# Four-stage residual block: recurrence, product-key lookup, quantised attention, routed experts

A Trainium2 kernel in raw Bass, and a series of changes to it. Each change is traced through the code, then its result is given.

Four stages run in sequence over 2048 tokens, each made of blocks in which every engine has its own instruction stream and only counting semaphores order them. In attention, a loop of 8 head pairs runs 32 units per pair: the tensor engine fills the two halves of `psS`, the vector engine copies them to `scores` with row maxima in `row`, the scalar engine takes exponentials, and transposes through `psP` feed the product in `psO`. The pool engine loads `qh`, `kh` and `sq[:, 0]` for each pair. In the expert stage, 32 trips each handle two experts over four 512-token blocks: up projections go to `psU`, `hidden` feeds down projections into the two one-bank halves of `psD`, and the vector engine adds them into `resid`. Weight slots `w_up` and `w_down` are refilled by DMA once `used0` or `used1` shows the slot is free.

## The inputs

The reference program's inputs, by name, type and shape:

~~~text
x: float32 [16, 128, 256]
ctx_2048: float32 [16, 128, 256]
L0_xattn_time_decay: float32 [256]
L0_xattn_time_first: float32 [256]
L0_ffn_Wq: float32 [256, 512]
L0_ffn_keys: float32 [4, 128, 2, 64]
L0_ffn_e_down: float32 [2048, 256]
L0_ffn_e_up: float32 [2048, 256]
L1_xattn_Wq: float32 [256, 256]
L1_xattn_bq: float32 [256]
L1_xattn_Wkv: float32 [256, 512]
L1_xattn_bkv: float32 [512]
L1_xattn_Wp: float32 [256, 256]
L1_xattn_bp: float32 [256]
L1_ffn_gate_w: float32 [60, 256]
L1_ffn_shared_gate_w: float32 [1, 256]
L1_ffn_w13: float32 [60, 352, 256]
L1_ffn_w2: float32 [60, 256, 176]
L1_ffn_se_gate_up_w: float32 [1408, 256]
L1_ffn_se_down_w: float32 [256, 704]
~~~

## The kernel

This version passes the check below. Parts that the changes do not touch are left out, as marked.

~~~python
import concourse.bass as bass
from concourse import mybir
from contextlib import ExitStack
F32 = mybir.dt.float32
BF16 = mybir.dt.bfloat16
U32 = mybir.dt.uint32
ALU = mybir.AluOpType
ACT = mybir.ActivationFunctionType
AX = mybir.AxisListType
P = 128
BATCH, SEQ, DIM = 16, 128, 256
TILES = BATCH * SEQ // P
TOKENS = TILES * P
CH = DIM // P
EPS = 1e-5
ROUND = 12582912.0
BLK = 512
BLKS = TOKENS // BLK
PK_HEADS, PK_KEYS, PK_TOP, PK_DK = 4, 128, 8, 64
PK_EXPERTS = 2048
PK_ROWS = PK_EXPERTS // P
HEADS, HD = 16, 16
LN255 = 5.541263545158426
MOE, INTER, SH_INTER, MOE_TOP = 60, 176, 704, 4
SHARED = SH_INTER // INTER
EXPERTS = MOE + SHARED
REST = INTER - P
UPCOLS = 2 * P + 64 + REST
def counter(engine, semaphore):
    count = [0]
    def link(instruction):
        instruction.then_inc(semaphore, 1)
        count[0] += 1
        engine.wait_ge(semaphore, count[0])
# ... lines 35 to 49 left out
def norm_std(nc, act, work, var_ready, std_ready):
    act.wait_ge(var_ready, 1)
    nc.scalar.activation(work[:, 1, :], work[:, 0, :], ACT.Sqrt).then_inc(std_ready, 1)
# ... lines 53 to 64 left out
def stage_recurrence(nc, ctx, sem, sb, ps, g):
# ... lines 66 to 85 left out
    with nc.Block() as block:
        @block.sync
        def _(sp):
            sp.dma_start(resid[:, :, :], g["x"].rearrange("(i p) d -> p i d", p=P)).then_inc(g["x_in"], 16)
            sp.dma_start(par[:, 0, :], g["td"]).then_inc(par_in, 16)
            sp.dma_start(par[:, 1, :], g["tf"]).then_inc(par_in, 16)
            sp.dma_start(ctxT[:, :, :], g["ctxT_d"].rearrange("(c p) t -> p c t", p=P)).then_inc(g["ctx_in"], 16)
        @block.gpsimd
        def _(pool):
            nc.gpsimd.memset(ident[:, :], 0.0).then_inc(pool_ms, 1)
            pool.wait_ge(pool_ms, 1)
            nc.gpsimd.affine_select(out=ident[:, :], in_=ident[:, :], compare_op=ALU.not_equal, fill=1.0,
                                    base=0, pattern=[[-1, P]], channel_multiplier=1).then_inc(g["ident_ready"], 1)
            pool.wait_ge(par_ready, 1)
            for c in range(CH):
                if c:
                    pool.wait_ge(scans_done, 2 * c)
                nc.gpsimd.memset(decay[:, :], 1.0).then_inc(pool_ms, 1)
                pool.wait_ge(pool_ms, 3 * c + 2)
                nc.gpsimd.tensor_scalar(decay[:, :], decay[:, :], par[:, 5, c:c + 1], None, ALU.mult).then_inc(pool_ms, 1)
                pool.wait_ge(pool_ms, 3 * c + 3)
                nc.gpsimd.memset(decay[:, :].rearrange("p (b t) -> p b t", t=SEQ)[:, :, 0], 0.0).then_inc(pool_ms, 1)
                pool.wait_ge(pool_ms, 3 * c + 4)
                pool.sem_inc(decay_ready, 1)
                pool.wait_ge(ev_ready, c + 1)
                if c:
                    pool.wait_ge(num_done, c)
                nc.gpsimd.tensor_scalar(cur_v[:, :], ev[:, c, :], par[:, 7, c:c + 1], None, ALU.mult)
                nc.gpsimd.tensor_scalar(cur_k[:, :], ek[:, c, :], par[:, 7, c:c + 1], None, ALU.mult).then_inc(cur_ready, 1)
        @block.scalar
        def _(act):
            norm_std(nc, act, work, var_ready, std_ready)
            act.wait_ge(par_in, 32)
            nc.scalar.activation(par[:, 4, :], par[:, 0, :], ACT.Exp).then_inc(achain, 1)
            act.wait_ge(achain, 1)
            nc.scalar.activation(par[:, 5, :], par[:, 4, :], ACT.Exp, scale=-1.0)
            act.wait_ge(m_ready, 1)
            nc.scalar.activation(par[:, 6, :], par[:, 2, :], ACT.Exp, scale=-1.0)
            nc.scalar.activation(par[:, 7, :], par[:, 3, :], ACT.Exp).then_inc(par_ready, 1)
            for i in range(TILES):
                act.wait_ge(transposed, i + 1)
                nc.scalar.activation(ek[:, :, i * P:(i + 1) * P],
                                     psT[:, i % 2, 0:DIM].rearrange("p (c t) -> p c t", c=CH),
                                     ACT.Exp).then_inc(evacuated, 1)
# ... lines 130 to 163 left out
        def _(pe):
            pe.wait_ge(g["ident_ready"], 1)
            for i in range(TILES):
                transpose_tile(nc, pe, i, xn, psT, ident, normed, transposed, evacuated)
            pe.wait_ge(num_done, CH)
            for i in range(TILES):
                if i >= 2:
                    pe.wait_ge(y_added, i - 1)
                for c in range(CH):
                    last = nc.tensor.transpose(psY[:, i % 2, c * P:(c + 1) * P], yT[:, c, i * P:(i + 1) * P], ident[:, :])
                last.then_inc(y_back, 1)
def stage_product_keys(nc, ctx, sem, sb, ps, g):
# ... lines 176 to 178 left out
    PICKS = PK_HEADS * PK_TOP
    TPG = P // PICKS
    GROUPS = TOKENS // TPG
    GPT = P // TPG
    HALF = GPT // 2
# ... lines 184 to 191 left out
    def first(name, shape, dtype=F32):
        return choice.enter_context(nc.sbuf_tensor(name, shape, dtype))
# ... lines 194 to 207 left out
    scratch = nc.dram_tensor("pk_scratch", (3, TOKENS, PICKS), F32, kind="Internal").ap()
    s = {n: sem("b_" + n) for n in (
        "var std normed transposed evacuated chain w_in wide_in mix_ready mix_copied scored scores_used "
        "packed_ready packed_out rows_in rows_tr groups_ready iotas col_ready row_ready spread down_done act_ready hid_ready "
        "hid_used out_done added pool_chain act_used").split()}
    sc = ctx.enter_context(ExitStack())
    psT = sc.enter_context(nc.psum_tensor("b_psT", [P, 2, BLK], F32))
    psS = sc.enter_context(nc.psum_tensor("b_psS", [P, 2, G8 * PK_KEYS], F32))
    with nc.Block() as block:
        @block.sync
        def _(sp):
            sp.dma_start(wqT[:, :, :], g["pk_wqT_d"].rearrange("(q p) c -> p q c", p=PK_DK)).then_inc(s["w_in"], 16)
            sp.dma_start(keysT[:, :, :], g["pk_keysT_d"].rearrange("(q p) k -> p q k", p=PK_DK)).then_inc(s["w_in"], 16)
            sp.dma_start(downT[:, :, :], g["pk_downT_d"].rearrange("(c p) e -> p c e", p=P)).then_inc(s["wide_in"], 16)
            sp.dma_start(up[:, :, :], g["pk_up_d"].rearrange("(r p) c -> p r c", p=P)).then_inc(s["wide_in"], 16)
        @block.gpsimd
        def _(pool):
            for table, pattern in ((iota8, [[1, PK_TOP]]), (iota128, [[1, P]])):
                nc.gpsimd.iota(table[:, :], pattern, base=0, channel_multiplier=0,
                               allow_small_or_imprecise_dtypes=True).then_inc(s["iotas"], 1)
            nc.gpsimd.iota(rowtab[:, :, :], [[1, PK_ROWS], [0, TPG]], base=0, channel_multiplier=0,
                           allow_small_or_imprecise_dtypes=True).then_inc(s["pool_chain"], 1)
            pool.wait_ge(s["pool_chain"], 1)
            nc.gpsimd.affine_select(out=rowtab[:, :, :], in_=rowtab[:, :, :], compare_op=ALU.is_ge, fill=-1.0,
                                    base=0, pattern=[[0, PK_ROWS], [-PICKS, TPG]], channel_multiplier=1).then_inc(s["pool_chain"], 1)
            pool.wait_ge(s["pool_chain"], 2)
            nc.gpsimd.affine_select(out=rowtab[:, :, :], in_=rowtab[:, :, :], compare_op=ALU.is_ge, fill=-1.0,
                                    base=PICKS - 1, pattern=[[0, PK_ROWS], [PICKS, TPG]], channel_multiplier=-1).then_inc(s["iotas"], 1)
        @block.scalar
        def _(act):
            norm_std(nc, act, work, s["var"], s["std"])
            act.wait_ge(s["mix_ready"], 1)
            for c in range(CH):
                last = nc.scalar.activation(mix[:, c, :], psS[:, c, :], ACT.Copy)
            last.then_inc(s["mix_copied"], 1)
            for i in range(TILES):
                act.wait_ge(s["transposed"], i + 1)
                nc.scalar.activation(xnT[:, :, i * P:(i + 1) * P],
                                     psT[:, i % 2, 0:DIM].rearrange("p (c t) -> p c t", c=CH),
                                     ACT.Copy).then_inc(s["evacuated"], 1)
        @block.vector
        def _(dve):
# ... lines 250 to 253 left out
            for i in range(TILES):
                if i + 2 < TILES:
                    norm_tile(nc, dve, i + 2, resid, xn, mv, work, s["normed"], s["transposed"])
                dve.wait_ge(s["scored"], i + 1)
                part = psS[:, i % 2, :].rearrange("p (g k) -> p g k", g=G8)
                tv = top_v[:, i % 2, :, :]
# ... lines 260 to 303 left out
        def _(pe):
            pe.wait_ge(s["w_in"], 32)
            for c in range(CH):
                for q in range(G8):
                    last = nc.tensor.matmul(psS[:, c, q * PK_KEYS:(q + 1) * PK_KEYS], wqT[:, q, c * P:(c + 1) * P],
                                            keysT[:, q, :], start=True, stop=True)
            last.then_inc(s["mix_ready"], 1)
            for i in range(TILES + 1):
                if i < TILES:
                    transpose_tile(nc, pe, i, xn, psT, ident, s["normed"], s["transposed"], s["evacuated"])
                if i == 0:
                    pe.wait_ge(s["mix_copied"], 1)
                    continue
                j = i - 1
                pe.wait_ge(s["evacuated"], j + 1)
                if j >= 2:
                    pe.wait_ge(s["scores_used"], j - 1)
                for n in range(2):
                    for c in range(CH):
                        last = nc.tensor.matmul(psS[:, j % 2, n * BLK:(n + 1) * BLK], xnT[:, c, j * P:(j + 1) * P],
                                                mix[:, c, n * BLK:(n + 1) * BLK], start=(c == 0), stop=(c == CH - 1))
                last.then_inc(s["scored"], 1)
    choice.close()
    rows = sb("pk_rows", [P, 3, GROUPS // P, P])
# ... lines 328 to 334 left out
    psR = sc.enter_context(nc.psum_tensor("b_psR", [P, BLK], F32))
    psD = sc.enter_context(nc.psum_tensor("b_psD", [P, 2, BLK], F32))
    psG = sc.enter_context(nc.psum_tensor("b_psG", [P, GPT, PK_ROWS, TPG], F32))
    psO = sc.enter_context(nc.psum_tensor("b_psO", [P, BLK], F32))
    with nc.Block() as block:
        @block.sync
        def _(sp):
            sp.wait_ge(s["packed_ready"], 1)
            for v in range(3):
                sp.dma_start(scratch[v].rearrange("(i p) k -> p i k", p=P), packed[:, v, :, :]).then_inc(s["packed_out"], 16)
            sp.wait_ge(s["packed_out"], 48)
            for v in range(3):
                sp.dma_start(rows[:, v, :, :],
                             scratch[v].rearrange("(j p t) k -> p j (t k)", p=P, t=TPG)).then_inc(s["rows_in"], 16)
        @block.vector
        def _(dve):
# ... lines 351 to 368 left out
            for i in range(TILES):
# ... lines 370 to 374 left out
                if i:
                    dve.wait_ge(s["out_done"], i)
                off = i * P % BLK
                for r in range(PK_ROWS):
                    last = nc.vector.tensor_tensor(hid[:, r, :].rearrange("p (g t) -> p g t", t=TPG), psG[:, :, r, :],
                                                   act_d[:, r, off:off + P].rearrange("p (g t) -> p g t", t=TPG), ALU.mult)
                last.then_inc(s["hid_ready"], 1)
                dve.wait_ge(s["out_done"], i + 1)
                nc.vector.tensor_tensor(resid[:, i, :], psO[:, 0:DIM], resid[:, i, :], ALU.add).then_inc(s["added"], 1)
        @block.gpsimd
        def _(pool):
            pool.wait_ge(s["groups_ready"], 3)
            for n in range(2 * TILES):
                if n >= 2:
                    pool.wait_ge(s["spread"], n - 1)
                g0 = n * HALF
                for k in range(HALF):
                    last = nc.gpsimd.tensor_scalar(colhot[:, n % 2, k, :], iota128[:, :], groups[:, 1, g0 + k:g0 + k + 1], None,
                                                   ALU.is_equal)
                last.then_inc(s["col_ready"], 1)
        @block.scalar
        def _(act):
            for n in range(BLKS * PK_ROWS):
                blk, r = n // PK_ROWS, n % PK_ROWS
                act.wait_ge(s["down_done"], n + 1)
                if r == 0 and blk:
                    act.wait_ge(s["hid_ready"], blk * BLK // P)
                nc.scalar.activation(act_d[:, r, :], psD[:, n % 2, :], ACT.Silu).then_inc(s["act_ready"], 1)
        @block.tensor
        def _(pe):
# ... lines 405 to 412 left out
            for i in range(TILES):
# ... lines 414 to 433 left out
                if i:
                    pe.wait_ge(s["added"], i)
                for r in range(PK_ROWS):
                    last = nc.tensor.matmul(psO[:, 0:DIM], hid[:, r, :], up[:, r, :], start=(r == 0), stop=(r == PK_ROWS - 1))
                last.then_inc(s["out_done"], 1)
    sc.close()
def stage_attention(nc, ctx, sem, sb, ps, g):
    resid, ctxT, xnT, ident, xn = g["resid"], g["ctxT"], g["xnT"], g["ident"], g["xn"]
    stats, mv, work = g["stats"], g["mv"], g["work"]
    PAIRS = HEADS // 2
    K3 = 3 * HD
    PADDED = 64
    identb = sb("c_identb", [P, P], BF16)
    qT = sb("c_qT", [P, PAIRS, TOKENS], BF16)
    kT = sb("c_kT", [P, PAIRS, TOKENS], BF16)
    values = sb("c_values", [P, TILES, DIM], BF16)
    heads_out = sb("c_heads_out", [P, TILES, DIM])
    wp = sb("c_wp", [P, CH, DIM])
    bp = sb("c_bp", [P, DIM])
    v_scale = sb("c_v_scale", [P, CH, 3])
    q_scale = sb("c_q_scale", [P, HEADS, TILES])
    scratch = ctx.enter_context(ExitStack())
    def first(name, shape, dtype=F32):
        return scratch.enter_context(nc.sbuf_tensor(name, shape, dtype))
    wq = first("c_wq", [P, CH, DIM])
    wkv = first("c_wkv", [P, CH, 2 * DIM])
    bq = first("c_bq", [P, 2 * DIM])
    bv = first("c_bv", [P, CH])
    vT = first("c_vT", [P, CH, TOKENS])
    v_int = first("c_v_int", [P, CH, TOKENS], BF16)
    qk = first("c_qk", [P, 2, 2, HEADS, HD])
    amax = first("c_amax", [P, 2, 3, 2, HEADS])
    khat = first("c_khat", [P, 3, HEADS, HD])
    qrows = first("c_qrows", [P, 2, HEADS, PADDED], BF16)
    krows = first("c_krows", [P, 2, HEADS, PADDED], BF16)
    s = {n: sem("c_" + n) for n in (
        "var std normed transposed evacuated chain w_in late_in projected v_mm v_copied v_ready v_tr v_back "
        "rows_ready rows_tr rows_back consts pool_chain qk_free q_loaded scale_neg scored s_taken bias_ready exp_done "
        "rounded p_tr p_back pv_done normalised bchain inverted o_tr o_back out_done added wp_ready scale_ready").split()}
    sc = ctx.enter_context(ExitStack())
    psT = sc.enter_context(nc.psum_tensor("c_psT", [P, 2, BLK], F32))
    psQ = sc.enter_context(nc.psum_tensor("c_psQ", [P, 2, BLK], F32))
    psV = sc.enter_context(nc.psum_tensor("c_psV", [P, 2, BLK], F32))
    psR = sc.enter_context(nc.psum_tensor("c_psR", [P, 2, PAIRS, P], BF16))
    with nc.Block() as block:
        @block.sync
        def _(sp):
            sp.dma_start(wkv[:, :, :], g["wkv_d"].rearrange("(c p) n -> p c n", p=P)).then_inc(s["w_in"], 16)
            sp.dma_start(bv[:, :], g["bv_d"]).then_inc(s["w_in"], 16)
            sp.dma_start(wq[:, :, :], g["wq_d"].rearrange("(c p) n -> p c n", p=P)).then_inc(s["w_in"], 16)
            sp.dma_start(bq[:, 0:DIM], g["bq_d"].to_broadcast([P, DIM])).then_inc(s["w_in"], 16)
            sp.dma_start(bq[:, DIM:], g["bkv_d"][:, 0:DIM].to_broadcast([P, DIM])).then_inc(s["w_in"], 16)
            sp.dma_start(bp[:, :], g["bp_d"].to_broadcast([P, DIM])).then_inc(s["late_in"], 16)
            sp.dma_start(wp[:, :, :], g["wp_d"].rearrange("(c p) n -> p c n", p=P)).then_inc(s["late_in"], 16)
        @block.gpsimd
        def _(pool):
            nc.gpsimd.tensor_copy(identb[:, :], ident[:, :])
            nc.gpsimd.memset(qrows[:, :, :, :], 0.0)
            nc.gpsimd.memset(krows[:, :, :, :], 0.0).then_inc(s["consts"], 1)
        def store_rows(i, act):
            for n, dst in ((2 * i, qT), (2 * i + 1, kT)):
                act.wait_ge(s["rows_tr"], n + 1)
                nc.scalar.activation(dst[:, :, i * P:(i + 1) * P], psR[:, n % 2, :, :], ACT.Copy).then_inc(s["rows_back"], 1)
        @block.scalar
        def _(act):
            act.wait_ge(s["w_in"], 80)
            for n in range(CH * BLKS):
                c, b = n // BLKS, n % BLKS
                act.wait_ge(s["v_mm"], n + 1)
                nc.scalar.activation(vT[:, c, b * BLK:(b + 1) * BLK], psV[:, n % 2, :], ACT.Identity,
                                     bias=bv[:, c:c + 1]).then_inc(s["v_copied"], 1)
            norm_std(nc, act, work, s["var"], s["std"])
            for i in range(TILES):
                act.wait_ge(s["transposed"], i + 1)
                nc.scalar.activation(xnT[:, :, i * P:(i + 1) * P],
                                     psT[:, i % 2, 0:DIM].rearrange("p (c t) -> p c t", c=CH),
                                     ACT.Copy).then_inc(s["evacuated"], 1)
                if i:
                    store_rows(i - 1, act)
            store_rows(TILES - 1, act)
        @block.vector
        def _(dve):
# ... lines 516 to 534 left out
            for i in range(TILES):
# ... lines 536 to 557 left out
                for part in range(3):
                    kp = krows[:, u, :, part * HD:(part + 1) * HD]
                    copy = nc.vector.tensor_copy(kp, khat[:, part, :, :])
                    if part == 2:
                        copy.then_inc(s["rows_ready"], 1)
                    else:
                        link(copy)
                        link(nc.vector.tensor_tensor(khat[:, part + 1, :, :], khat[:, part, :, :], kp, ALU.subtract))
# ... lines 566 to 606 left out
                    pe.wait_ge(s["v_back"], i - 1)
                for c in range(CH):
                    last = nc.tensor.transpose(psV[:, i % 2, 0:P].bitcast(BF16)[:, c * P:(c + 1) * P],
                                               v_int[:, c, i * P:(i + 1) * P], identb[:, :])
                last.then_inc(s["v_tr"], 1)
    sc.close()
    scratch.close()
    qh = sb("c_qh", [P, TOKENS], BF16)
    kh = sb("c_kh", [P, TOKENS], BF16)
    sq = sb("c_sq", [P, 2, TILES, 2])
    scores = sb("c_scores", [P, 2, TOKENS])
    exps = sb("c_exps", [P, 2, TOKENS])
    probs = sb("c_probs", [P, 2, TOKENS], BF16)
    probsT = sb("c_probsT", [P, 2, TILES, P], BF16)
    row = sb("c_row", [P, 4, 6])
    UNITS = 2 * TILES
    HALFW = TOKENS // 2
    TR, PV = 2, 3
    sc = ctx.enter_context(ExitStack())
    psS = sc.enter_context(nc.psum_tensor("c_psS", [P, 2, HALFW], F32))
    psP = sc.enter_context(nc.psum_tensor("c_psP", [P, TILES, P], BF16))
    psO = sc.enter_context(nc.psum_tensor("c_psO", [P, 2, BLK], F32))
    with nc.Block() as block:
        @block.tensor
        def _(pe):
            with pe.Fori(0, PAIRS) as p:
                base = p * UNITS
                pe.wait_ge(s["q_loaded"], p + 1)
                for n in range(UNITS + PV):
                    if n < UNITS:
                        u, i = n // TILES, n % TILES
                        r0 = PADDED * u
                        for half in range(2):
                            pe.wait_ge(s["s_taken"], (base + n) * 2 + half - 1 if n or half else base * 2)
                            for b in range(2):
                                k0 = half * HALFW + b * BLK
                                last = nc.tensor.matmul(psS[:, half, b * BLK:(b + 1) * BLK], qh[r0:r0 + K3, i * P:(i + 1) * P],
                                                        kh[r0:r0 + K3, k0:k0 + BLK],
                                                        start=True, stop=True)
                            last.then_inc(s["scored"], 1)
                    m = n - TR
                    if 0 <= m < UNITS:
                        pe.wait_ge(s["rounded"], base + m + 1)
                        pe.wait_ge(s["p_back"], base + m)
                        for c in range(TILES):
                            last = nc.tensor.transpose(psP[:, c, :], probs[:, m % 2, c * P:(c + 1) * P], identb[:, :])
                        last.then_inc(s["p_tr"], 1)
                    m = n - PV
                    if m >= 0:
                        u = m // TILES
                        pe.wait_ge(s["normalised"], base + m - 1 if m else base)
                        pe.wait_ge(s["p_back"], base + m + 1)
                        for c in range(TILES):
                            last = nc.tensor.matmul(psO[:, m % 2, 0:HD], probsT[:, m % 2, c, :],
                                                    values[:, c, bass.ds((p * 2 + u) * HD, HD)],
                                                    start=(c == 0), stop=(c == TILES - 1))
                        last.then_inc(s["pv_done"], 1)
        @block.gpsimd
        def _(pool):
            with pool.Fori(0, PAIRS) as p:
                base = p * UNITS
                pool.wait_ge(s["scored"], base * 2)
                nc.gpsimd.tensor_copy(qh[:, :], qT[:, bass.ds(p, 1), :].rearrange("p a t -> p (a t)"))
                nc.gpsimd.tensor_copy(kh[:, :], kT[:, bass.ds(p, 1), :].rearrange("p a t -> p (a t)")).then_inc(s["q_loaded"], 1)
                pool.wait_ge(s["exp_done"], base)
                nc.gpsimd.tensor_copy(sq[:, 0, :, :], q_scale[:, bass.ds(p * 2, 2), :].rearrange("p h i -> p i h")).then_inc(s["pool_chain"], 1)
                pool.wait_ge(s["pool_chain"], p + 1)
                pool.sem_inc(s["scale_ready"], 1)
        @block.scalar
        def _(act):
            with act.Fori(0, PAIRS) as p:
                base = p * UNITS
                act.wait_ge(s["scale_ready"], p + 1)
                for n in range(UNITS + TR):
                    if n < UNITS:
                        u, i = n // TILES, n % TILES
                        act.wait_ge(s["bias_ready"], base + n + 1)
                        if n >= 2:
                            act.wait_ge(s["rounded"], base + n - 1)
                        nc.scalar.activation(exps[:, n % 2, :], scores[:, n % 2, :], ACT.Exp, bias=row[:, n % 4, 3:4],
                                             scale=sq[:, 0, i, u:u + 1], accum_out=row[:, n % 4, 4:5]).then_inc(s["exp_done"], 1)
                    m = n - TR
                    if m >= 0:
                        act.wait_ge(s["p_tr"], base + m + 1)
                        if m >= 2:
                            act.wait_ge(s["pv_done"], base + m - 1)
                        nc.scalar.activation(probsT[:, m % 2, :, :], psP[:, :, :], ACT.Copy).then_inc(s["p_back"], 1)
        @block.vector
        def _(dve):
            with dve.Fori(0, PAIRS) as p:
                base = p * UNITS
                dve.wait_ge(s["scale_ready"], p + 1)
                nc.vector.tensor_scalar(sq[:, 1, :, :], sq[:, 0, :, :], -1.0, None, ALU.mult).then_inc(s["scale_neg"], 1)
                dve.wait_ge(s["scale_neg"], p + 1)
                for n in range(UNITS + PV):
                    if n < UNITS:
                        u, i = n // TILES, n % TILES
                        r = row[:, n % 4, :]
                        if n >= 2:
                            dve.wait_ge(s["exp_done"], base + n - 1)
                        for half in range(2):
                            dve.wait_ge(s["scored"], (base + n) * 2 + half + 1)
                            nc.vector.tensor_scalar(scores[:, n % 2, half * HALFW:(half + 1) * HALFW], psS[:, half, :], 0.0, -3.0e38,
                                                    ALU.add, ALU.max, accum_out=r[:, half:half + 1]).then_inc(s["s_taken"], 1)
                        dve.wait_ge(s["s_taken"], (base + n) * 2 + 2)
                        nc.vector.tensor_tensor(r[:, 2:3], r[:, 0:1], r[:, 1:2], ALU.max).then_inc(s["bchain"], 1)
                        dve.wait_ge(s["bchain"], base + n + 1)
                        nc.vector.tensor_scalar(r[:, 3:4], r[:, 2:3], sq[:, 1, i, u:u + 1], LN255, ALU.mult, ALU.add).then_inc(s["bias_ready"], 1)
                    m = n - 1
                    if 0 <= m < UNITS:
                        dve.wait_ge(s["exp_done"], base + m + 1)
                        if m >= 2:
                            dve.wait_ge(s["p_tr"], base + m - 1)
                        nc.vector.tensor_scalar(probs[:, m % 2, :], exps[:, m % 2, :], ROUND, ROUND, ALU.add,
                                                ALU.subtract).then_inc(s["rounded"], 1)
                    m = n - PV
                    if m >= 0:
                        h, i, r = p * 2 + m // TILES, m % TILES, row[:, m % 4, :]
                        nc.vector.reciprocal(r[:, 5:6], r[:, 4:5]).then_inc(s["inverted"], 1)
                        dve.wait_ge(s["inverted"], base + m + 1)
                        dve.wait_ge(s["pv_done"], base + m + 1)
                        nc.vector.tensor_scalar(heads_out[:, i, bass.ds(h * HD, HD)], psO[:, m % 2, 0:HD], r[:, 5:6], None,
                                                ALU.mult).then_inc(s["normalised"], 1)
    sc.close()
    sc = ctx.enter_context(ExitStack())
    oT = sb("c_oT", [P, 2, DIM])
    psT2 = sc.enter_context(nc.psum_tensor("c_psT2", [P, 2, BLK], F32))
    psO2 = sc.enter_context(nc.psum_tensor("c_psO2", [P, 2, BLK], F32))
    with nc.Block() as block:
        @block.tensor
        def _(pe):
            for i in range(TILES + 1):
                if i < TILES:
                    if i >= 2:
                        pe.wait_ge(s["o_back"], i - 1)
                    for c in range(CH):
                        last = nc.tensor.transpose(psT2[:, i % 2, c * P:(c + 1) * P], heads_out[:, i, c * P:(c + 1) * P], ident[:, :])
                    last.then_inc(s["o_tr"], 1)
                if i:
                    j = i - 1
                    pe.wait_ge(s["o_back"], j + 1)
                    if j >= 2:
                        pe.wait_ge(s["added"], j - 1)
                    for c in range(CH):
                        last = nc.tensor.matmul(psO2[:, j % 2, 0:DIM], oT[:, j % 2, c * P:(c + 1) * P], wp[:, c, :],
                                                start=(c == 0), stop=(c == CH - 1))
                    last.then_inc(s["out_done"], 1)
        @block.scalar
        def _(act):
            for i in range(TILES):
                act.wait_ge(s["o_tr"], i + 1)
                if i >= 2:
                    act.wait_ge(s["out_done"], i - 1)
                nc.scalar.activation(oT[:, i % 2, :], psT2[:, i % 2, 0:DIM], ACT.Copy).then_inc(s["o_back"], 1)
        @block.vector
        def _(dve):
            dve.wait_ge(s["late_in"], 32)
            for i in range(TILES):
                nc.vector.tensor_tensor(resid[:, i, :], resid[:, i, :], bp[:, :], ALU.add).then_inc(s["bchain"], 1)
            dve.wait_ge(s["bchain"], PAIRS * UNITS + TILES)
            for i in range(TILES):
                dve.wait_ge(s["out_done"], i + 1)
                nc.vector.tensor_tensor(resid[:, i, :], psO2[:, i % 2, 0:DIM], resid[:, i, :], ALU.add).then_inc(s["added"], 1)
    sc.close()
def stage_experts(nc, ctx, sem, sb, ps, g):
    resid, xnT, ident, xn = g["resid"], g["xnT"], g["ident"], g["xn"]
    stats, mv, work = g["stats"], g["mv"], g["work"]
    LOG = MOE + 1
# ... lines 775 to 788 left out
    s = {n: sem("d_" + n) for n in (
        "var std normed transposed evacuated chain g_in iota logged lready exp_done routed "
        "w0_in w1_in up_done h0_done silu h_ready down_done added sig used0 used1").split()}
    sc = ctx.enter_context(ExitStack())
    psT = sc.enter_context(nc.psum_tensor("d_psT", [P, 2, BLK], F32))
    psL = sc.enter_context(nc.psum_tensor("d_psL", [P, 2, BLK], F32))
    with nc.Block() as block:
        @block.sync
        def _(sp):
            sp.dma_start(gates[:, :, :], g["gates_d"].rearrange("(c p) n -> p c n", p=P)).then_inc(s["g_in"], 16)
        @block.gpsimd
        def _(pool):
            nc.gpsimd.iota(iota[:, :], [[1, MOE]], base=0, channel_multiplier=0,
                           allow_small_or_imprecise_dtypes=True).then_inc(s["iota"], 1)
        @block.scalar
        def _(act):
            norm_std(nc, act, work, s["var"], s["std"])
            for i in range(TILES + 1):
                if i < TILES:
                    act.wait_ge(s["transposed"], i + 1)
                    nc.scalar.activation(xnT[:, :, i * P:(i + 1) * P],
                                         psT[:, i % 2, 0:DIM].rearrange("p (c t) -> p c t", c=CH),
                                         ACT.Copy).then_inc(s["evacuated"], 1)
                if i:
                    j, u = i - 1, (i - 1) % 2
                    act.wait_ge(s["lready"], j + 1)
                    nc.scalar.activation(pr[:, u, 0:MOE], logits[:, u, 0:MOE], ACT.Exp, bias=small[:, u, 0:1],
                                         accum_out=small[:, u, 1:2])
                    nc.scalar.activation(pr[:, u, MOE:LOG], logits[:, u, MOE:LOG], ACT.Exp, scale=-1.0).then_inc(s["exp_done"], 1)
        @block.vector
        def _(dve):
            link = counter(dve, s["chain"])
            norm_statistics(nc, dve, link, resid, stats, mv, work, s["var"], s["std"])
            for i in range(2):
                norm_tile(nc, dve, i, resid, xn, mv, work, s["normed"], s["transposed"])
            dve.wait_ge(s["iota"], 1)
            for i in range(TILES):
                if i + 2 < TILES:
                    norm_tile(nc, dve, i + 2, resid, xn, mv, work, s["normed"], s["transposed"])
                u = i % 2
                dve.wait_ge(s["logged"], i + 1)
                link(nc.vector.tensor_copy(logits[:, u, :], psL[:, u, 0:LOG]))
                nc.vector.tensor_reduce(small[:, u, 0:1], logits[:, u, 0:MOE], AX.X, ALU.max, negate=True).then_inc(s["lready"], 1)
                dve.wait_ge(s["exp_done"], i + 1)
                link(nc.vector.reciprocal(small[:, u, 2:3], small[:, u, 1:2]))
                link(nc.vector.tensor_scalar(pr[:, u, 0:MOE], pr[:, u, 0:MOE], small[:, u, 2:3], None, ALU.mult))
                link(nc.vector.max(top[:, u, :], pr[:, u, 0:MOE]))
                link(nc.vector.max_index(top_i[:, u, :], top[:, u, :], pr[:, u, 0:MOE]))
                link(nc.vector.tensor_copy(top_f[:, u, :], top_i[:, u, :]))
                w = route[:, i, 0:MOE]
                link(nc.vector.tensor_scalar(w, iota[:, :], top_f[:, u, 0:1], top[:, u, 0:1], ALU.is_equal, ALU.mult))
                for k in range(1, MOE_TOP):
                    link(nc.vector.tensor_scalar(term[:, u, :], iota[:, :], top_f[:, u, k:k + 1], top[:, u, k:k + 1],
                                                 ALU.is_equal, ALU.mult))
                    link(nc.vector.tensor_tensor(w, w, term[:, u, :], ALU.add))
                link(nc.vector.tensor_scalar(small[:, u, 3:4], pr[:, u, MOE:LOG], 1.0, None, ALU.add))
                link(nc.vector.reciprocal(small[:, u, 4:5], small[:, u, 3:4]))
                link(nc.vector.tensor_copy(route[:, i, MOE:EXPERTS], small[:, u, 4:5].to_broadcast([P, SHARED])))
        @block.tensor
        def _(pe):
            pe.wait_ge(s["g_in"], 16)
            for i in range(TILES + 1):
                if i < TILES:
                    transpose_tile(nc, pe, i, xn, psT, ident, s["normed"], s["transposed"], s["evacuated"])
                if i:
                    j = i - 1
                    pe.wait_ge(s["evacuated"], j + 1)
                    if j >= 2:
                        pe.wait_ge(s["lready"], j - 1)
                    for c in range(CH):
                        last = nc.tensor.matmul(psL[:, j % 2, 0:LOG], xnT[:, c, j * P:(j + 1) * P], gates[:, c, :],
                                                start=(c == 0), stop=(c == CH - 1))
                    last.then_inc(s["logged"], 1)
    sc.close()
    sc = ctx.enter_context(ExitStack())
    psU = sc.enter_context(nc.psum_tensor("d_psU", [P, 2, 3, BLK], F32))
    psD = sc.enter_context(nc.psum_tensor("d_psD", [P, 2, BLK], F32))
    STEPS = 2 * BLKS
    loads = (s["w0_in"], s["w1_in"])
    with nc.Block() as block:
        @block.sync
        def _(sp):
            with sp.Fori(0, EXPERTS // 2) as e:
                for x in range(2):
                    sp.wait_ge((s["used0"], s["used1"])[x], e)
                    sp.dma_start(w_up[:, x, :, :], g["up13_d"][bass.ds(e * 2 + x, 1), :, :].rearrange("e (c p) n -> p (e c) n", p=P)).then_inc(loads[x], 16)
                    sp.dma_start(w_down[:, x, 0, :], g["w2_d"][bass.ds(e * 2 + x, 1), 0:P, :].rearrange("e i d -> i (e d)")).then_inc(loads[x], 16)
                    sp.dma_start(w_down[0:REST, x, 1, :], g["w2_d"][bass.ds(e * 2 + x, 1), P:INTER, :].rearrange("e i d -> i (e d)")).then_inc(loads[x], 16)
        @block.tensor
        def _(pe):
            with pe.Fori(0, EXPERTS // 2) as e:
                base = e * STEPS
                for n in range(STEPS + 1):
                    if n < STEPS:
                        x, b = n // BLKS, n % BLKS
                        if b == 0:
                            pe.wait_ge(loads[x], (e + 1) * 48)
                        if n >= 2:
                            pe.wait_ge(s["h_ready"], base + n - 1)
                        cols = xnT[:, :, b * BLK:(b + 1) * BLK]
                        for k in range(3):
                            width = P if k < 2 else UPCOLS - 2 * P
                            for c in range(CH):
                                last = nc.tensor.matmul(psU[0:width, n % 2, k, :], w_up[:, x, c, k * P:k * P + width], cols[:, c, :],
                                                        start=(c == 0), stop=(c == CH - 1))
                        last.then_inc(s["up_done"], 1)
                    if n:
                        m = n - 1
                        x, b = m // BLKS, m % BLKS
                        pe.wait_ge(s["h_ready"], base + m + 1)
                        for half in range(2):
                            pe.wait_ge(s["added"], (base + m) * 2 + half - 1 if m or half else base * 2)
                            for j in range(2):
                                t0 = (2 * half + j) * P
                                out = psD[:, half, j * DIM:(j + 1) * DIM]
                                nc.tensor.matmul(out, hidden[:, m % 2, 0, t0:t0 + P], w_down[:, x, 0, :], start=True, stop=False)
                                last = nc.tensor.matmul(out, hidden[0:REST, m % 2, 1, t0:t0 + P], w_down[0:REST, x, 1, :], start=False, stop=True)
                            last.then_inc(s["down_done"], 1)
                        if b == BLKS - 1:
                            pe.wait_ge(s["down_done"], (base + m) * 2 + 2)
                            pe.sem_inc((s["used0"], s["used1"])[x], 1)
        @block.scalar
        def _(act):
            with act.Fori(0, EXPERTS // 2) as e:
                base = e * STEPS
                for n in range(STEPS):
                    act.wait_ge(s["up_done"], base + n + 1)
                    if n >= 2:
                        act.wait_ge(s["h_ready"], base + n - 1)
                    nc.scalar.activation(gate[:, n % 2, 0, :], psU[:, n % 2, 0, :], ACT.Silu)
                    nc.scalar.activation(gate[0:REST, n % 2, 1, :], psU[0:REST, n % 2, 2, :], ACT.Silu).then_inc(s["silu"], 1)
        @block.vector
        def _(dve):
            with dve.Fori(0, EXPERTS // 2) as e:
                base = e * STEPS
                for n in range(STEPS + 1):
                    if n < STEPS:
                        dve.wait_ge(s["silu"], base + n + 1)
                        if n >= 2:
                            dve.wait_ge(s["down_done"], (base + n - 1) * 2)
                        nc.vector.tensor_tensor(hidden[:, n % 2, 0, :], gate[:, n % 2, 0, :], psU[:, n % 2, 1, :], ALU.mult)
                        nc.vector.tensor_tensor(hidden[0:REST, n % 2, 1, :], gate[0:REST, n % 2, 1, :], psU[64:64 + REST, n % 2, 2, :],
                                                ALU.mult).then_inc(s["h_ready"], 1)
                    if n:
                        m = n - 1
                        x, b = m // BLKS, m % BLKS
                        for half in range(2):
                            dve.wait_ge(s["down_done"], (base + m) * 2 + half + 1)
                            for j in range(2):
                                i = b * BLK // P + 2 * half + j
                                last = nc.vector.scalar_tensor_tensor(resid[:, i, :], psD[:, half, j * DIM:(j + 1) * DIM],
                                                                      route[:, i, bass.ds(e * 2 + x, 1)], resid[:, i, :],
                                                                      ALU.mult, ALU.add)
                            last.then_inc(s["added"], 1)
    sc.close()
def stage_store(nc, ctx, sem, sb, ps, g):
# ... lines 945 to 947 left out
        def _(sp):
            sp.dma_start(g["out"].rearrange("b t d -> t b d"), g["resid"][:, :, :]).then_inc(stored, 16)
            sp.wait_ge(stored, 16)
def build(nc, arrays, out, stages=4):
    with ExitStack() as ctx:
        def sem(name):
            return ctx.enter_context(nc.semaphore(name))
        def sb(name, shape, dtype=F32):
            return ctx.enter_context(nc.sbuf_tensor(name, shape, dtype))
        def ps(name, shape, dtype=F32):
            return ctx.enter_context(nc.psum_tensor(name, shape, dtype))
# ... lines 959 to 970 left out
        for n, stage in enumerate((stage_recurrence, stage_product_keys, stage_attention, stage_experts)[:stages]):
            with ExitStack() as own:
                def own_sb(name, shape, dtype=F32):
                    return own.enter_context(nc.sbuf_tensor(name, shape, dtype))
                def own_ps(name, shape, dtype=F32):
                    return own.enter_context(nc.psum_tensor(name, shape, dtype))
# ... lines 977 to 1008 left out
def kernel(**inputs):
# ... lines 1010 to 1014 left out
    aps = {n: nc.dram_tensor("in_" + n, a.shape, mybir.dt.from_np(a.dtype), kind="ExternalInput").ap() for n, a in arrays.items()}
    out = nc.dram_tensor("out", (BATCH, SEQ, DIM), F32, kind="ExternalOutput").ap()
# ... lines 1017 to 1020 left out
~~~

## The check

Each version is built for the chip and then run in the instruction-level simulator with its race detector on. The run must end, and the outputs must be finite and agree with the reference within bounds. A version can fail by a data race (a PSUM bank conflict among them), a semaphore race, a deadlock, NaN or inf, wrong values, a read of memory that it has not written, or a refusal by the build. The simulator fills memory that was never written with NaN and refuses most reads of bytes that still belong to an earlier tile.

## Change 1, to the kernel above

~~~diff
--- before.py
+++ after.py
@@ -469,7 +469,7 @@
     s = {n: sem("c_" + n) for n in (
         "var std normed transposed evacuated chain w_in late_in projected v_mm v_copied v_ready v_tr v_back "
         "rows_ready rows_tr rows_back consts pool_chain qk_free q_loaded scale_neg scored s_taken bias_ready exp_done "
-        "rounded p_tr p_back pv_done normalised bchain inverted o_tr o_back out_done added wp_ready scale_ready").split()}
+        "rounded p_tr p_back pv_done normalised bchain inverted o_tr o_back out_done added scale_ready pair_free").split()}
     sc = ctx.enter_context(ExitStack())
     psT = sc.enter_context(nc.psum_tensor("c_psT", [P, 2, BLK], F32))
     psQ = sc.enter_context(nc.psum_tensor("c_psQ", [P, 2, BLK], F32))
@@ -629,6 +629,8 @@
     with nc.Block() as block:
         @block.tensor
         def _(pe):
+            for credited in ("s_taken", "p_back", "normalised"):
+                pe.sem_inc(s[credited], 1)
             with pe.Fori(0, PAIRS) as p:
                 base = p * UNITS
                 pe.wait_ge(s["q_loaded"], p + 1)
@@ -637,7 +639,7 @@
                         u, i = n // TILES, n % TILES
                         r0 = PADDED * u
                         for half in range(2):
-                            pe.wait_ge(s["s_taken"], (base + n) * 2 + half - 1 if n or half else base * 2)
+                            pe.wait_ge(s["s_taken"], (base + n) * 2 + half if n or half else base * 2 + 1)
                             for b in range(2):
                                 k0 = half * HALFW + b * BLK
                                 last = nc.tensor.matmul(psS[:, half, b * BLK:(b + 1) * BLK], qh[r0:r0 + K3, i * P:(i + 1) * P],
@@ -647,15 +649,15 @@
                     m = n - TR
                     if 0 <= m < UNITS:
                         pe.wait_ge(s["rounded"], base + m + 1)
-                        pe.wait_ge(s["p_back"], base + m)
+                        pe.wait_ge(s["p_back"], base + m + 1)
                         for c in range(TILES):
                             last = nc.tensor.transpose(psP[:, c, :], probs[:, m % 2, c * P:(c + 1) * P], identb[:, :])
                         last.then_inc(s["p_tr"], 1)
                     m = n - PV
                     if m >= 0:
                         u = m // TILES
-                        pe.wait_ge(s["normalised"], base + m - 1 if m else base)
-                        pe.wait_ge(s["p_back"], base + m + 1)
+                        pe.wait_ge(s["normalised"], base + m if m else base + 1)
+                        pe.wait_ge(s["p_back"], base + m + 2)
                         for c in range(TILES):
                             last = nc.tensor.matmul(psO[:, m % 2, 0:HD], probsT[:, m % 2, c, :],
                                                     values[:, c, bass.ds((p * 2 + u) * HD, HD)],
@@ -663,12 +665,11 @@
                         last.then_inc(s["pv_done"], 1)
         @block.gpsimd
         def _(pool):
+            pool.sem_inc(s["pair_free"], 1)
             with pool.Fori(0, PAIRS) as p:
-                base = p * UNITS
-                pool.wait_ge(s["scored"], base * 2)
+                pool.wait_ge(s["pair_free"], p + 1)
                 nc.gpsimd.tensor_copy(qh[:, :], qT[:, bass.ds(p, 1), :].rearrange("p a t -> p (a t)"))
                 nc.gpsimd.tensor_copy(kh[:, :], kT[:, bass.ds(p, 1), :].rearrange("p a t -> p (a t)")).then_inc(s["q_loaded"], 1)
-                pool.wait_ge(s["exp_done"], base)
                 nc.gpsimd.tensor_copy(sq[:, 0, :, :], q_scale[:, bass.ds(p * 2, 2), :].rearrange("p h i -> p i h")).then_inc(s["pool_chain"], 1)
                 pool.wait_ge(s["pool_chain"], p + 1)
                 pool.sem_inc(s["scale_ready"], 1)
@@ -708,7 +709,7 @@
                             dve.wait_ge(s["scored"], (base + n) * 2 + half + 1)
                             nc.vector.tensor_scalar(scores[:, n % 2, half * HALFW:(half + 1) * HALFW], psS[:, half, :], 0.0, -3.0e38,
                                                     ALU.add, ALU.max, accum_out=r[:, half:half + 1]).then_inc(s["s_taken"], 1)
-                        dve.wait_ge(s["s_taken"], (base + n) * 2 + 2)
+                        dve.wait_ge(s["s_taken"], (base + n) * 2 + 3)
                         nc.vector.tensor_tensor(r[:, 2:3], r[:, 0:1], r[:, 1:2], ALU.max).then_inc(s["bchain"], 1)
                         dve.wait_ge(s["bchain"], base + n + 1)
                         nc.vector.tensor_scalar(r[:, 3:4], r[:, 2:3], sq[:, 1, i, u:u + 1], LN255, ALU.mult, ALU.add).then_inc(s["bias_ready"], 1)
@@ -727,6 +728,7 @@
                         dve.wait_ge(s["pv_done"], base + m + 1)
                         nc.vector.tensor_scalar(heads_out[:, i, bass.ds(h * HD, HD)], psO[:, m % 2, 0:HD], r[:, 5:6], None,
                                                 ALU.mult).then_inc(s["normalised"], 1)
+                dve.sem_inc(s["pair_free"], 1)
     sc.close()
     sc = ctx.enter_context(ExitStack())
     oT = sb("c_oT", [P, 2, DIM])
@@ -868,9 +870,11 @@
     with nc.Block() as block:
         @block.sync
         def _(sp):
+            sp.sem_inc(s["used0"], 1)
+            sp.sem_inc(s["used1"], 1)
             with sp.Fori(0, EXPERTS // 2) as e:
                 for x in range(2):
-                    sp.wait_ge((s["used0"], s["used1"])[x], e)
+                    sp.wait_ge((s["used0"], s["used1"])[x], e + 1)
                     sp.dma_start(w_up[:, x, :, :], g["up13_d"][bass.ds(e * 2 + x, 1), :, :].rearrange("e (c p) n -> p (e c) n", p=P)).then_inc(loads[x], 16)
                     sp.dma_start(w_down[:, x, 0, :], g["w2_d"][bass.ds(e * 2 + x, 1), 0:P, :].rearrange("e i d -> i (e d)")).then_inc(loads[x], 16)
                     sp.dma_start(w_down[0:REST, x, 1, :], g["w2_d"][bass.ds(e * 2 + x, 1), P:INTER, :].rearrange("e i d -> i (e d)")).then_inc(loads[x], 16)
~~~

The change gives `s_taken`, `p_back`, `normalised`, `used0` and `used1` one early increment each, raises waits on them by one, and gates the pool's pair loads on a new `pair_free`. Two things are to be checked: whether every wait on a credited semaphore still stands for the same completed work, and whether `pair_free` arrives only after all reads of `qh`, `kh` and `sq[:, 0]` in that pair.

The vector engine adds 1 to `s_taken` per half, so half `half` of unit U = `base + n` is its read 2U+half+1. The tensor engine needs the previous unit's read, 2U+half-1; its threshold 2U+half less the credit is that number, and `base * 2 + 1` leaves all `base * 2` reads. The maximum waits for 2U+3, which leaves 2U+2, both halves. On `p_back`, `base + m + 1` leaves `base + m` copies of `psP`, and `base + m + 2` leaves unit `m`'s own copy. On `normalised`, `base + m` leaves `base + m - 1`, the read of `psO[:, m % 2]` two units back. `used0` and `used1` at `e + 1` leave `e` finished experts.

`dve.sem_inc(s["pair_free"], 1)` follows the vector engine's waits for `scored` at `base * 2 + 64`, `exp_done` at `base + 32` and `scale_neg` at `p + 1`. Matmuls complete in program order, so every read of `qh`, `kh` and `sq[:, 0]` in the pair is over. The Trainium skill's PSUM page says a standalone increment can precede completion of an engine instruction ahead of it; that instruction here writes `heads_out` from `psO` and `r`. The pool's wait for `p + 1` takes its own credit and p finished pairs.

Verdict: it passes the check.

Result: the version passed the check.

## Change 2, on top of change 1

~~~diff
--- before.py
+++ after.py
@@ -870,16 +870,15 @@
     with nc.Block() as block:
         @block.sync
         def _(sp):
-            sp.sem_inc(s["used0"], 1)
-            sp.sem_inc(s["used1"], 1)
             with sp.Fori(0, EXPERTS // 2) as e:
                 for x in range(2):
-                    sp.wait_ge((s["used0"], s["used1"])[x], e + 1)
+                    sp.wait_ge((s["used0"], s["used1"])[x], e)
                     sp.dma_start(w_up[:, x, :, :], g["up13_d"][bass.ds(e * 2 + x, 1), :, :].rearrange("e (c p) n -> p (e c) n", p=P)).then_inc(loads[x], 16)
                     sp.dma_start(w_down[:, x, 0, :], g["w2_d"][bass.ds(e * 2 + x, 1), 0:P, :].rearrange("e i d -> i (e d)")).then_inc(loads[x], 16)
                     sp.dma_start(w_down[0:REST, x, 1, :], g["w2_d"][bass.ds(e * 2 + x, 1), P:INTER, :].rearrange("e i d -> i (e d)")).then_inc(loads[x], 16)
         @block.tensor
         def _(pe):
+            pe.sem_inc(s["added"], 1)
             with pe.Fori(0, EXPERTS // 2) as e:
                 base = e * STEPS
                 for n in range(STEPS + 1):
@@ -901,7 +900,7 @@
                         x, b = m // BLKS, m % BLKS
                         pe.wait_ge(s["h_ready"], base + m + 1)
                         for half in range(2):
-                            pe.wait_ge(s["added"], (base + m) * 2 + half - 1 if m or half else base * 2)
+                            pe.wait_ge(s["added"], (base + m) * 2 + half if m or half else base * 2 + 1)
                             for j in range(2):
                                 t0 = (2 * half + j) * P
                                 out = psD[:, half, j * DIM:(j + 1) * DIM]
~~~

The change removes the early increments of `used0` and `used1` and lowers their wait by one, and adds an early increment of `added` with its waits raised by one. Two things are to be checked: whether the weight loads overwrite `w_up` and `w_down` only after the previous expert's matmuls finish, and whether each wait on `added` proves that its `psD` half has been read.

The tensor engine raises `(s["used0"], s["used1"])[x]` once per trip, when `b == BLKS - 1`, behind its wait for `down_done` at `(base + m) * 2 + 2`. Steps 0 to 3 use slot 0 and steps 4 to 7 slot 1. Matmuls complete in program order, so that count means every up and down matmul of the slot's expert has finished. With no early increment, `e` stands for `e` finished experts in the slot. Trip 0 waits for 0, with nothing to protect, and trip `e` takes the increment made in trip `e - 1`.

Each half of `psD` is one 2 KiB bank. With M = `base + m`, the vector engine's read of half `half` at step M is its (2M+half+1)th increment of `added`. Rewriting that half at step M needs the read from step M-1, number 2M+half-1. The new threshold 2M+half less the tensor engine's own credit is that number. For `m` = 0, both halves wait for `base * 2 + 1`, which leaves all `base * 2` earlier reads. Those adds need no tensor-engine work of the present trip, so the wait is met.

Verdict: it passes the check.

Result: the version passed the check.

## Change 3, on top of change 1

~~~diff
--- before.py
+++ after.py
@@ -880,6 +880,7 @@
                     sp.dma_start(w_down[0:REST, x, 1, :], g["w2_d"][bass.ds(e * 2 + x, 1), P:INTER, :].rearrange("e i d -> i (e d)")).then_inc(loads[x], 16)
         @block.tensor
         def _(pe):
+            pe.sem_inc(s["added"], 1)
             with pe.Fori(0, EXPERTS // 2) as e:
                 base = e * STEPS
                 for n in range(STEPS + 1):
@@ -901,7 +902,7 @@
                         x, b = m // BLKS, m % BLKS
                         pe.wait_ge(s["h_ready"], base + m + 1)
                         for half in range(2):
-                            pe.wait_ge(s["added"], (base + m) * 2 + half - 1 if m or half else base * 2)
+                            pe.wait_ge(s["added"], (base + m) * 2 + half if m or half else base * 2 + 1)
                             for j in range(2):
                                 t0 = (2 * half + j) * P
                                 out = psD[:, half, j * DIM:(j + 1) * DIM]
~~~

The change increments `added` once on the tensor engine before the expert loop and raises the tensor engine's waits on `added` by one. Two things are to be checked: whether each raised wait proves that the vector engine has read the `psD` half about to be rewritten, and whether the wait for the first half of each expert pair can be met by increments that do not depend on it.

With M = `base + m`, the vector engine reads `psD[:, half, ...]` in two `scalar_tensor_tensor` instructions on a strict FIFO queue, and the second raises `added`. That makes the read of half `half` at step M its increment 2M+half+1. The tensor engine rewrites the half at step M and needs the read from step M-1, which is 2M+half-1. The raised threshold is 2M+half and one count is the tensor engine's own, so exactly 2M+half-1 reads stand behind it. At `m` = 0 both halves wait for `base * 2 + 1`, leaving `base * 2` reads, every one of the earlier trips.

`base` is `e * STEPS`, or 8`e`, so the first-half threshold is 16`e`+1. In trip 0 the credit alone meets it. In later trips, the 16`e`th vector increment belongs to step 7, half 1 of the previous trip. It waits for `down_done` at 16`e`, and the tensor engine issued those matmuls at `n` = 8 of that trip, ahead of the present wait. Nothing queued behind the wait is needed to satisfy it.

Verdict: it passes the check.

Result: the version passed the check.

## Change 4, to the kernel above

~~~diff
--- before.py
+++ after.py
@@ -708,7 +708,7 @@
                             dve.wait_ge(s["scored"], (base + n) * 2 + half + 1)
                             nc.vector.tensor_scalar(scores[:, n % 2, half * HALFW:(half + 1) * HALFW], psS[:, half, :], 0.0, -3.0e38,
                                                     ALU.add, ALU.max, accum_out=r[:, half:half + 1]).then_inc(s["s_taken"], 1)
-                        dve.wait_ge(s["s_taken"], (base + n) * 2 + 2)
+                        dve.wait_ge(s["s_taken"], (base + n) * 2 + 3)
                         nc.vector.tensor_tensor(r[:, 2:3], r[:, 0:1], r[:, 1:2], ALU.max).then_inc(s["bchain"], 1)
                         dve.wait_ge(s["bchain"], base + n + 1)
                         nc.vector.tensor_scalar(r[:, 3:4], r[:, 2:3], sq[:, 1, i, u:u + 1], LN255, ALU.mult, ALU.add).then_inc(s["bias_ready"], 1)
~~~

The change raises by one the vector engine's wait on `s_taken` that stands before the maximum of `r[:, 0:1]` and `r[:, 1:2]`. Two things are to be checked: whether both `accum_out` writes have landed when that maximum reads them, and whether `s_taken` can reach the new threshold from increments that do not themselves lie behind the wait.

`s_taken` is raised by the `tensor_scalar` in the `half` loop, once per half, and starts without any early increment here. In unit 0 of pair 0 the two instructions bring it to 2. That count already means both `accum_out` columns, `r[:, 0:1]` and `r[:, 1:2]`, have landed. The new threshold for `n` = 0 is 3, so the maximum is held although its inputs are ready.

The third increment would come from unit 1's first-half `tensor_scalar`, which stands after this maximum in the same vector stream. The vector engine therefore waits for its own later instruction.

The others cannot supply it. The tensor engine passes unit 1's waits for `s_taken` at 1 and 2, bringing `scored` to 4, and stops at unit 2, half 0, which needs 3. The scalar engine waits for `bias_ready` at 1, raised only behind the held maximum. The pool, having loaded pair 0, waits for `scored` at 64. `s_taken` stays at 2 and no stream advances.

Verdict: it deadlocks.

Result: the version deadlocked.

~~~text
DeadlockException: Deadlock detected!
simulate(): machine quiescent with 16 timeline(s) still parked — deadlock:
  Core 0: DVE waits for an instruction of its own.
  The program has branches, so an instruction said to be still to come may never run.
  Core 0: DVE is stuck at I-6890 (TensorTensor, kernel.py:712): c_s_taken (Sem174) is 2 and must be >= 3. DVE I-6882 (TensorScalarPtr, kernel.py:709) adds 1 on each pass of its loop, and DVE is stuck in that loop at I-6890; 63 more instructions would add to it.
  Core 0: PL is stuck at I-9773 (FusedRegOps, just before kernel.py:669): c_scored (Sem173) is 4 and must be >= 64. PE I-4831
~~~

## Change 5, to the kernel above

~~~diff
--- before.py
+++ after.py
@@ -876,6 +876,7 @@
                     sp.dma_start(w_down[0:REST, x, 1, :], g["w2_d"][bass.ds(e * 2 + x, 1), P:INTER, :].rearrange("e i d -> i (e d)")).then_inc(loads[x], 16)
         @block.tensor
         def _(pe):
+            pe.sem_inc(s["added"], 1)
             with pe.Fori(0, EXPERTS // 2) as e:
                 base = e * STEPS
                 for n in range(STEPS + 1):
@@ -897,7 +898,7 @@
                         x, b = m // BLKS, m % BLKS
                         pe.wait_ge(s["h_ready"], base + m + 1)
                         for half in range(2):
-                            pe.wait_ge(s["added"], (base + m) * 2 + half - 1 if m or half else base * 2)
+                            pe.wait_ge(s["added"], (base + m) * 2 + half if m or half else base * 2 + 1)
                             for j in range(2):
                                 t0 = (2 * half + j) * P
                                 out = psD[:, half, j * DIM:(j + 1) * DIM]
~~~

The change adds one increment of `added` by the tensor engine ahead of the expert loop and raises by one the thresholds at which that engine waits on `added`. Two things are to be checked: whether `added` reaches the first threshold of every iteration without work queued behind that wait, and whether each threshold covers the vector engine's last read of the `psD` half being reused.

The first threshold in a trip is `base * 2 + 1`, and `base` is 8`e`, so it is 16`e`+1. One count comes from `pe.sem_inc(s["added"], 1)`, which precedes the loop on the waiting engine itself; trip 0 needs no more. For `e` of 1 or above, the other 16`e` are the vector engine's two increments for each of 8`e` finished steps. The last of these waits for `down_done` at 16`e`, raised by matmuls that the tensor engine issued at `n` = 8 of the preceding trip. Those are ahead of the wait, so it is reached.

With M = `base + m`, the vector read of `psD` half `half` at step M is increment 2M+half+1. A rewrite at step M must follow the read at step M-1, increment 2M+half-1. The threshold 2M+half contains the credit and exactly that many reads. At `m` = 0 both halves use 16`e`+1, which contains all 16`e` reads, including step M-1's half 1. Each half is its own 2 KiB bank, so writing one while the other is read shares no bank.

Verdict: it passes the check.

Result: the version passed the check.
